# A change to a kernel

A Trainium2 kernel in raw Bass. Each change is traced through the code before it is run; then its result is given, and at the end why.

## The inputs

The reference program's inputs, by name, type and shape:

~~~text
L0_attn_x: float32 [2, 2048, 256]
L0_attn_Wq: float32 [256, 256]
L0_attn_Wk: float32 [256, 256]
L0_attn_Wv: float32 [256, 256]
L0_attn_Wu: float32 [256, 256]
L0_attn_Wo: float32 [256, 256]
L0_ffn_W_r: float32 [256, 256]
L0_ffn_W_k: float32 [256, 256]
L0_ffn_W_v: float32 [256, 256]
L0_ffn_mu_r: float32 [256]
L0_ffn_mu_k: float32 [256]
~~~

## The kernel

This version passes the check below. Parts that the changes do not touch are left out, as marked.

~~~python
from contextlib import ExitStack
import concourse.bass as bass
from concourse import mybir
F32 = mybir.dt.float32
F32R = mybir.dt.float32r
I32 = mybir.dt.int32
ALU = mybir.AluOpType
ACT = mybir.ActivationFunctionType
AX_X = mybir.AxisListType.X
P = 128
D = 256
HALVES = D // P
HEAD = 16
HEADS = D // HEAD
TILES = 4
BLOCK = TILES * P
ROW = TILES * D
BANK = 512
# ... lines 19 to 28 left out
SUMMED = ATT_W + ("v",)
FFN = [(1, b) for b in range(8)] + [(2, b) for b in range(8)]
def macaron(nc, x, w_t, mu_r, mu_k, out):
# ... lines 32 to 36 left out
    with ExitStack() as ctx:
        def sb(name, shape, dt=F32):
            return ctx.enter_context(nc.sbuf_tensor(name, shape, dt))
        def sem(name):
            return ctx.enter_context(nc.semaphore(name))
# ... lines 42 to 96 left out
        raw_ffn = silu_u[:, 4 * ROW:4 * ROW + 2 * HALVES * D].rearrange("p (n c e) -> p n c e", n=2, c=HALVES)
        raw_att = q_store[:, 3 * ROW:3 * ROW + 3 * HALVES * D].rearrange("p (n c e) -> p n c e", n=3, c=HALVES)
        gate = sb("gate", [P, 2, BANK])
        squares = sb("squares", [P, 2, BANK])
        wv = sb("wv", [P, HALVES, D])
        wo = sb("wo", [P, HALVES, D])
        raw_ffn_v = sb("raw_ffn_v", [P, HALVES, D])
        wsum = sb("wsum", [P, len(SUMMED), D])
        g_acc = sb("g_acc", [P, HALVES, D])
        kv_bd = sb("kv_bd", [P, batches, HALVES, P])
        mean_w = sb("mean_w", [P, P])
        head_t = sb("head_t", [P, heads])
        psK = ctx.enter_context(nc.psum_tensor("psK", [P, 2, BANK], F32))
        psRV = ctx.enter_context(nc.psum_tensor("psRV", [P, 2, BANK], F32))
        psA = ctx.enter_context(nc.psum_tensor("psA", [P, 2, BANK], F32))
        psX = ctx.enter_context(nc.psum_tensor("psX", [P, 2, BANK], F32))
        s_var0 = sem("s_var0")
        s_ln0 = sem("s_ln0")
        s_t0 = sem("s_t0")
        s_prev0 = sem("s_prev0")
        s_mix0 = sem("s_mix0")
        s_x0 = [sem(f"s_x0_{t}") for t in range(TILES)]
        s_x_in = [sem(f"s_x_in_{b}") for b in range(NB)]
        s_w_in = {name: sem(f"s_w_in_{name}") for name in (*FFN_W, *ATT_W, "v", "o")}
        s_mu_in = sem("s_mu_in")
        s_mu_t = sem("s_mu_t")
        s_mu = sem("s_mu")
        s_const = sem("s_const")
        s_zero = sem("s_zero")
        s_one_mu = sem("s_one_mu")
        s_wsum = sem("s_wsum")
        s_wmean = sem("s_wmean")
        s_wcen = sem("s_wcen")
        s_ffn_hi = sem("s_ffn_hi")
        s_ffn_lo = [sem(f"s_ffn_lo_{name}") for name in FFN_W]
        s_att_hi = sem("s_att_hi")
        s_att_lo = sem("s_att_lo")
        s_bnA = sem("s_bnA")
        s_aggA = sem("s_aggA")
        s_mvA = sem("s_mvA")
        s_lnA = sem("s_lnA")
        s_xn = sem("s_xn")
        s_xn0 = sem("s_xn0")
        s_tA = sem("s_tA")
        s_quads = sem("s_quads")
        s_prev = sem("s_prev")
        s_mix = sem("s_mix")
        s_halo = sem("s_halo")
        s_hi_k = sem("s_hi_k")
        s_hi_r = sem("s_hi_r")
        s_lo_k = sem("s_lo_k")
        s_lo_r = sem("s_lo_r")
        s_k = sem("s_k")
        s_relu = sem("s_relu")
        s_act_hi = sem("s_act_hi")
        s_sq = sem("s_sq")
        s_act = sem("s_act")
        s_act_lo = sem("s_act_lo")
        s_act_first = sem("s_act_first")
        s_act_12 = sem("s_act_12")
        s_act_lo_12 = sem("s_act_lo_12")
        s_r = sem("s_r")
        s_gate = sem("s_gate")
        s_v = sem("s_v")
        s_gated = sem("s_gated")
        s_x1 = sem("s_x1")
        s_x3 = sem("s_x3")
        s_bnB = sem("s_bnB")
        s_aggB = sem("s_aggB")
        s_mvB = sem("s_mvB")
        s_lnB = sem("s_lnB")
        s_tB = sem("s_tB")
        s_x2hi = sem("s_x2hi")
        s_x2lo = sem("s_x2lo")
        s_ku = sem("s_ku")
        s_kt = sem("s_kt")
        s_kt_hi = sem("s_kt_hi")
        s_kt_lo = sem("s_kt_lo")
        s_x1hi = sem("s_x1hi")
        s_x1lo = sem("s_x1lo")
        s_sig = sem("s_sig")
        s_silu = sem("s_silu")
        s_gt = sem("s_gt")
        s_gacc = sem("s_gacc")
        s_q = sem("s_q")
        s_relu_q = sem("s_relu_q")
        s_kv = sem("s_kv")
        s_kvbd = sem("s_kvbd")
        s_o = sem("s_o")
        s_squares = sem("s_squares")
        s_gu = sem("s_gu")
# ... lines 188 to 195 left out
        s_wo_hi = sem("s_wo_hi")
        s_wo_lo = sem("s_wo_lo")
        s_wo = sem("s_wo")
        s_x2 = sem("s_x2")
        s_f_last = sem("s_f_last")
        s_gated_last = sem("s_gated_last")
        s_x3_odd = sem("s_x3_odd")
        s_x3_even = sem("s_x3_even")
        s_out = sem("s_out")
        NEWTON_OPS = 8
        LAST = len(FFN) - 1
        FROM_PSUM = 13
        SHARED = 12
        def lows(n):
            return 2 * n - (n >= SHARED)
        def psum_squares(n):
            return 2 * (n - NB + 1) - (n >= SHARED)
        def row(tile, block, start=0, n=ROW):
            return tile[:, block * ROW + start:block * ROW + start + n]
        def tile_row(tile, block, t):
            return row(tile, block, t * D, D)
        def q_half(a, m):
            return row(q_store, a % HELD, m * BLOCK, BLOCK)
        def added(n):
            stage, b = FFN[n]
            return (s_x1 if stage == 1 else s_x3), 2 * (b + 1)
        def mix_part(n, rk, h):
            return 4 * (n - 1) + 2 * h + rk + 1
        def first_part(rk, g, h):
            return 4 * rk + 2 * g + h + 1
        xn_vector = {0: (0, 1, 2, 3), 1: (0, 1, 2, 3), 2: (0, 1, 2)}
        def normalized(n, t):
            vector = t in xn_vector.get(n, ())
            tiles = sorted((m, u) for m in range(n + 1) for u in range(TILES)
                           if (u in xn_vector.get(m, ())) == vector)
            return (s_xn0 if vector else s_xn), tiles.index((n, t)) + 1
        def parts(n):
            return 2 * (n - 1)
        def mix_of(n, rk, h):
            if n == 0 and rk == 1:
                return gout[:].rearrange("p t d -> p (t d)")[:, h * BLOCK:(h + 1) * BLOCK]
# ... lines 237 to 246 stand in the diff
            return 2 * n - 2 * (n in TURNED and n > TURNED[0])
        def half(g):
            return slice(g * D, (g + 1) * D)
        def first_rows(g, h):
            return (psA, psRV)[g][:, h, 0:D]
        def gate_of(n):
            if n > NB and n % 2:
                return k_tok[:].rearrange("p (g t) d -> p g (t d)", g=2)
            return gate[:]
        APART = (13, 14)
        def value_of(n):
            return psX if n in APART else psRV
        def last_of(t):
            return (psA, psK)[t % 2][:, t // 2, 0:D]
        def first_r_bank(g):
            return (psX, psRV)[g][:, 1, :]
        def mean_of(name):
            if name == "v":
                return psA[:, 1, 0:D]
            if name == "u":
                return psRV[:, 0, 0:D]
            half = ("k", "q").index(name)
            return psX[:, 0, half * D:(half + 1) * D]
        def by_head(ap):
            return ap.rearrange("p (g e) -> p g e", e=HEAD)
        def norm_half(engine, g):
            tiles = by_head(gout[:, 2 * g:2 * g + 2, :].rearrange("p t d -> p (t d)"))
            n = heads // 2
            return engine.tensor_tensor(
                tiles, tiles, head_rn[:, g * n:(g + 1) * n].unsqueeze(2).to_broadcast([P, n, HEAD]), ALU.mult)
        block = ctx.enter_context(nc.Block())
        def raw_of(i):
            return raw_ffn_v[:] if FFN_W[i] == "ffn_v" else raw_ffn[:, i, :, :]
        def weight_rows(name):
            return w_t[name].rearrange("(c p) e -> p c e", p=P)
        @block.sync
        def _(sp):
            def load_x(b):
                sp.dma_start(row(xs, b).rearrange("p (t d) -> p t d", t=TILES),
                             x[b * BLOCK:(b + 1) * BLOCK, :].rearrange("(t p) d -> p t d", p=P)
                             ).then_inc(s_x_in[b], 16)
            def store_x(b):
                sp.wait_ge(s_x3, 2 * (b + 1))
                sp.dma_start(out[b * BLOCK:(b + 1) * BLOCK, :].rearrange("(t p) d -> p t d", p=P),
                             row(xs, b).rearrange("p (t d) -> p t d", t=TILES)).then_inc(s_out, 16)
            for t in (0, 2):
                sp.dma_start(tile_row(xs, 0, t), x[t * P:(t + 1) * P, :]).then_inc(s_x0[t], 16)
            sp.dma_start(raw_ffn[:, 0, :, :], weight_rows("ffn_k")).then_inc(s_w_in["ffn_k"], 16)
            load_x(1)
            sp.dma_start(raw_ffn[:, 1, :, :], weight_rows("ffn_r")).then_inc(s_w_in["ffn_r"], 16)
            sp.dma_start(raw_att[:, 0, :, :], weight_rows("k")).then_inc(s_w_in["k"], 16)
            sp.dma_start(raw_att[:, 1, :, :], weight_rows("u")).then_inc(s_w_in["u"], 16)
            sp.dma_start(raw_ffn_v[:], weight_rows("ffn_v")).then_inc(s_w_in["ffn_v"], 16)
            sp.dma_start(raw_att[:, 2, :, :], weight_rows("q")).then_inc(s_w_in["q"], 16)
            sp.dma_start(wv[:], weight_rows("v")).then_inc(s_w_in["v"], 16)
            load_x(2)
            sp.dma_start(wo[:], weight_rows("o")).then_inc(s_w_in["o"], 16)
            for b in range(3, NB):
# ... lines 305 to 315 stand in the diff
                                     ).then_inc(s_quads, 16)
            for b in range(NB - 1):
                store_x(b)
            for t in range(TILES):
                sp.wait_ge((s_x3_even, s_x3_odd)[t % 2], t // 2 + 1)
                sp.dma_start(out[(NB - 1) * BLOCK + t * P:(NB - 1) * BLOCK + (t + 1) * P, :],
                             tile_row(xs, NB - 1, t)).then_inc(s_out, 16)
            sp.wait_ge(s_out, 16 * (NB - 1 + TILES))
        @block.gpsimd
        def _(pool):
            nc.gpsimd.memset(ident[:], 0.0).then_inc(s_const, 1)
            nc.gpsimd.memset(head_mask[:], 1.0 / HEAD).then_inc(s_const, 1)
            nc.gpsimd.memset(minus_half[:], -0.5).then_inc(s_const, 1)
            nc.gpsimd.memset(mean_w[:], 1.0 / D).then_inc(s_const, 1)
            pool.wait_ge(s_const, 4)
            nc.gpsimd.affine_select(out=ident[:], in_=ident[:], compare_op=ALU.not_equal, fill=1.0, base=0,
                                    pattern=[[-1, P]], channel_multiplier=1).then_inc(s_const, 1)
            mask = by_head(head_mask[:])
            nc.gpsimd.affine_select(out=mask, in_=mask, compare_op=ALU.is_ge, fill=0.0, base=0,
                                    pattern=[[-HEAD, P // HEAD], [0, HEAD]],
                                    channel_multiplier=1).then_inc(s_const, 1)
            pool.wait_ge(s_const, 6)
            nc.gpsimd.affine_select(out=mask, in_=mask, compare_op=ALU.is_ge, fill=0.0, base=HEAD - 1,
                                    pattern=[[HEAD, P // HEAD], [0, HEAD]],
                                    channel_multiplier=-1).then_inc(s_const, 1)
            def scales_a(n):
                pool.wait_ge(s_aggA, 4 * (n + 1))
                nc.gpsimd.tensor_scalar(var_epsA[:], meanvarA[:, :, 1], 1.0, LN_EPS, ALU.mult, ALU.add
                                        ).then_inc(s_mvA, 1)
                for t in range(TILES):
                    pool.wait_ge(*normalized(n - 1, t))
                pool.wait_ge(s_mvA, n)
                nc.gpsimd.tensor_tensor(rstdA[:], var_epsA[:], minus_half[:], ALU.pow).then_inc(s_lnA, 1)
                pool.wait_ge(s_lnA, 3 * n - 2)
                nc.gpsimd.tensor_tensor(mean_rstdA[:], meanvarA[:, :, 0], rstdA[:], ALU.mult).then_inc(s_lnA, 1)
                pool.wait_ge(s_lnA, 3 * n - 1)
                nc.gpsimd.tensor_scalar(shiftA[:], mean_rstdA[:], -1.0, 0.0, ALU.mult, ALU.add).then_inc(s_lnA, 1)
            def scales_b(a):
                pool.wait_ge(s_aggB, 4 * (a + 1))
                nc.gpsimd.tensor_scalar(var_epsB[:, a, :], meanvarB[:, :, 1], 1.0, LN_EPS, ALU.mult, ALU.add
                                        ).then_inc(s_mvB, 1)
                pool.wait_ge(s_mvB, a + 1)
                nc.gpsimd.tensor_tensor(rstdB[:, a, :], var_epsB[:, a, :], minus_half[:], ALU.pow).then_inc(s_lnB, 1)
                pool.wait_ge(s_lnB, 2 * a + 1)
                nc.gpsimd.tensor_tensor(rstd2B[:, a, :], rstdB[:, a, :], rstdB[:, a, :],
                                        ALU.mult).then_inc(s_lnB, 1)
# ... lines 362 to 376 left out
            def act_low(n, squares=True):
                if squares:
                    act_squares(n)
                for h in range(HALVES):
                    pool.wait_ge(s_sq, parts(n) + h + 1)
                    nc.gpsimd.tensor_tensor(act_lo[:, h, :], act_k[:, h, :], act_hi[:, h, :].bitcast(F32),
                                            ALU.subtract).then_inc(s_act_lo, 1)
# ... lines 384 to 389 left out
            def weight_sum(name):
                pool.wait_ge(s_w_in[name], 16)
                w = wv[:] if name == "v" else raw_att[:, ATT_W.index(name)]
                nc.gpsimd.tensor_tensor(wsum[:, SUMMED.index(name), :], w[:, 0, :], w[:, 1, :],
# ... lines 394 to 406 left out
            def norm_second(j):
                pool.wait_ge(s_rn, j + 1)
                pool.wait_ge(s_gu, 2 * j + 2)
                norm_half(nc.gpsimd, 1).then_inc(s_gn1, 1)
            def act_low_12():
                pool.wait_ge(s_act_12, 1)
                nc.gpsimd.tensor_tensor(act_lo[:, 1, :], act_k[:, 1, :], act_hi[:, 1, :].bitcast(F32),
                                        ALU.subtract).then_inc(s_act_lo_12, 1)
            def act_low2(n):
                for h in range(HALVES):
                    pool.wait_ge(s_act, 2 * (n - NB) + h + 1)
                    nc.gpsimd.tensor_tensor(act_lo[:, h, :], act_k[:, h, :], act_hi[:, h, :].bitcast(F32),
                                            ALU.subtract).then_inc(s_act_lo, 1)
            def add_ffn2(n):
                b = FFN[n][1]
                for g in range(2):
                    pool.wait_ge(s_gated, 2 * n + g + 1)
                    xb = row(xs, b, g * BANK, BANK)
                    nc.gpsimd.tensor_tensor(xb, xb, gate_of(n)[:, g, :], ALU.add).then_inc(s_x3, 1)
            def ffn_weight_low(i):
                pool.wait_ge(s_ffn_hi, i + 1)
                nc.gpsimd.tensor_tensor(ffn_lo[:, i, :, :], raw_of(i), ffn_hi[:, i, :, :].bitcast(F32),
                                        ALU.subtract).then_inc(s_ffn_lo[i], 1)
            for g in range(2):
                pool.wait_ge(s_aggA, 2 * g + 2)
                tiles = slice(2 * g, 2 * g + 2)
                nc.gpsimd.tensor_scalar(var_epsA[:, tiles], meanvarA[:, tiles, 1], 1.0, LN_EPS, ALU.mult, ALU.add
                                        ).then_inc(s_var0, 1)
                pool.wait_ge(s_var0, g + 1)
                nc.gpsimd.tensor_tensor(rstdA[:, tiles], var_epsA[:, tiles], minus_half[:, tiles],
                                        ALU.pow).then_inc(s_ln0, 1)
            weight_sum("k")
            scales_a(1)
            pool.wait_ge(*normalized(1, 3))
            weight_sum("u")
            ffn_weight_low(0)
            weight_sum("q")
            ffn_weight_low(1)
            k_low(1)
            r_low(1, (0,))
            scales_a(2)
            weights_low((0,))
            pool.wait_ge(*normalized(2, 2))
# ... lines 450 to 456 stand in the diff
                    scales_a(3)
# ... lines 458 to 465 stand in the diff
                    weight_sum("v")
# ... lines 467 to 474 stand in the diff
            x1_low(6)
            scales_a(8)
            norm_second(1)
            act_low(7)
            kt_low(6)
            scales_b(7)
            x1_low(7)
            norm_second(2)
            kt_low(7)
            scales_a(9)
            k_low(8)
            scales_a(10)
            for n in range(8, 12):
                if n > 8:
                    scales_a(n + 2)
                norm_second(n - 5)
                act_low2(n)
                if n > 8:
                    add_ffn2(n - 1)
                k_low(n + 1)
                r_low(n + 1)
            scales_a(14)
            norm_second(7)
            act_low_12()
            k_low(13)
            r_low(13)
            add_ffn2(11)
            scales_a(15)
            pool.wait_ge(s_lo_k, parts(15))
            r_low(14)
            add_ffn2(12)
            add_ffn2(13)
            pool.wait_ge(s_lo_r, 2 * (len(FFN) - 1))
            add_ffn2(14)
            for t in (0, 2):
                pool.wait_ge(s_gated_last, t + 1)
                xb = tile_row(xs, NB - 1, t)
                nc.gpsimd.tensor_tensor(xb, xb, gate_of(LAST)[:, t // 2, 0:D], ALU.add).then_inc(s_x3_even, 1)
        @block.scalar
        def _(act):
            for t in (1, 3):
# ... lines 516 to 525 left out
            def normalize(n, tiles=range(TILES)):
                b = FFN[n][1]
                act.wait_ge(s_lnA, 3 * n)
                if n > 0:
                    act.wait_ge(s_tA, turned_before(n))
                for t in tiles:
                    if t in xn_vector.get(n, ()):
                        continue
                    nc.scalar.activation(rows_of(n)[:, t, :], tile_row(xs, b, t), ACT.Identity,
                                         bias=shiftA[:, t:t + 1], scale=rstdA[:, t:t + 1]).then_inc(s_xn, 1)
# ... lines 536 to 573 left out
            def activate_k(n, halves=range(HALVES)):
                for h in halves:
# ... lines 576 to 578 left out
                    elif n > 0 and h == 0:
# ... lines 580 to 601 left out
            def sigmoid_r(n, g):
# ... lines 603 to 605 left out
                rows = first_r_bank(g) if n == 0 else psRV[:, g, :]
                nc.scalar.activation(gate_of(n)[:, g, :], rows, ACT.Sigmoid).then_inc(s_gate, 1)
# ... lines 608 to 637 left out
                for m in range(HALVES):
                    act.wait_ge(s_q, 2 * a + m + 1)
                    nc.scalar.activation(q_half(a, m), psX[:, m, :], ACT.Relu).then_inc(s_relu_q, 1)
            def square_heads(j):
                ps = psA if j < BB else psK
                for g in range(2):
                    act.wait_ge(s_o, 2 * j + g + 1)
                    if j > 0 and g == 0:
                        act.wait_ge(s_ss, 2 * j)
                    nc.scalar.activation(squares[:, g, :], ps[:, g, :], ACT.Square,
                                         scale=float(HEAD) ** -0.5).then_inc(s_squares, 1)
            def keep_g_rows(j):
                for h in range(HALVES):
                    act.wait_ge(s_tg, 2 * j + h + 1)
                    if j > 0 and h == 0:
                        act.wait_ge(s_wo, 2 * j)
                    nc.scalar.activation(g_hi[:, h, :], psX[:, h, :], ACT.Identity).then_inc(s_g, 1)
            act.wait_ge(s_zero, 1)
            nc.scalar.activation(warm[:], warm[:], ACT.Sigmoid)
            first_column(0)
            act.wait_ge(s_one_mu, 1)
            for rk in range(2):
                for g in range(2):
                    for h in range(HALVES):
                        previous_first(rk, g, h)
            ffn_weight_high(0)
            ffn_weight_high(1)
            activate_k(0)
            sigmoid_r(0, 0)
            previous(1)
            mix_high(1, 0, (0,))
            sigmoid_r(0, 1)
            mix_high(1, 0, (1,))
            mix_high(1, 1)
            att_weight_high(0)
            att_weight_high(1)
            att_weight_high(2)
            ffn_weight_high(2)
            normalize(2)
            def front(i, nxt, a):
                if i == 1:
# ... lines 679 to 692 stand in the diff
                sigmoid_r(i, 0)
                if nxt is not None:
                    mix_high(nxt, 0)
            for i in range(1, 7):
                front(i, i + 1, i - 1)
                sigmoid_u(i - 1, 0)
                sigmoid_r(i, 1)
                sigmoid_u(i - 1, 1)
                if i > 1:
                    kt_high(i - 1, 0)
                sigmoid_u(i - 1, 2)
                sigmoid_u(i - 1, 3)
                if i > 1:
                    kt_high(i - 1, 1)
# ... lines 707 to 714 stand in the diff
                if i == 2:
                    act.wait_ge(s_w_in["o"], 16)
                    nc.scalar.activation(wo_hi[:], wo[:], ACT.Identity).then_inc(s_wo_hi, 1)
                relu_q(i - 1)
            front(7, None, 6)
            normalize(8)
            sigmoid_u(6, 0)
            sigmoid_r(7, 1)
            sigmoid_u(6, 1)
            kt_high(6, 0)
            sigmoid_u(6, 2)
            sigmoid_u(6, 3)
            kt_high(6, 1)
            keep_g_rows(1)
            square_heads(2)
            relu_q(6)
            x2_high(7)
            previous(8)
            x1_high(7)
            mix_high(8, 0)
            sigmoid_u(7, 0)
            sigmoid_u(7, 1)
            kt_high(7, 0)
            sigmoid_u(7, 2)
            sigmoid_u(7, 3)
            kt_high(7, 1)
            keep_g_rows(2)
            mix_high(8, 1)
            square_heads(3)
            relu_q(7)
            normalize(9)
            for n in range(8, 12):
                j = n - 5
                activate_k2(n)
                sigmoid_r(n, 0)
                sigmoid_r(n, 1)
                previous(n + 1, (0,))
                keep_g_rows(j)
                previous(n + 1, (1,))
                square_heads(j + 1)
                mix_high(n + 1, 0)
                mix_high(n + 1, 1)
                if n + 2 < 14:
                    normalize(n + 2)
# ... lines 759 to 765 left out
            normalize(14)
# ... lines 767 to 773 left out
            normalize(15)
# ... lines 775 to 784 left out
        def _(dve):
# ... lines 786 to 791 left out
            def center_weight(name, means):
                dve.wait_ge(s_wmean, means)
                w = wv[:] if name == "v" else raw_att[:, ATT_W.index(name)]
                nc.vector.tensor_tensor(w, w, mean_of(name).unsqueeze(1).to_broadcast([P, HALVES, D]),
                                        ALU.subtract).then_inc(s_wcen, 1)
            def bn_rows(n, tiles):
                stage, b = FFN[n]
                if n > 0 and 0 in tiles:
                    dve.wait_ge(s_aggA, 4 * n)
                if stage == 2:
                    dve.wait_ge(s_x2, 2 * (b + 1))
                elif b > 0:
                    dve.wait_ge(s_x_in[b], 16)
                for t in tiles:
                    if n == 0:
                        dve.wait_ge(s_x0[t], 16)
                    nc.vector.bn_stats(statsA[:, t, :], tile_row(xs, b, t)).then_inc(s_bnA, 1)
            def bn_all(n, tiles=range(TILES)):
                if n > 0:
                    if n > 1:
                        dve.wait_ge(s_lnA, 3 * (n - 1))
                    else:
                        dve.wait_ge(s_var0, 2)
                for t in tiles:
                    dve.wait_ge(s_bnA, 4 * n + t + 1)
                    nc.vector.bn_aggr(meanvarA[:, t, :], statsA[:, t, :]).then_inc(s_aggA, 1)
            def stats_a(n):
                bn_rows(n, range(TILES))
                bn_all(n)
            def stats_b(a):
                dve.wait_ge(s_x1, 2 * (a + 1))
                if a > 0:
                    dve.wait_ge(s_mvB, a)
                for t in range(TILES):
                    nc.vector.bn_stats(statsB[:, t, :], tile_row(xs, a, t)).then_inc(s_bnB, 1)
                for t in range(TILES):
                    dve.wait_ge(s_bnB, 4 * a + t + 1)
                    nc.vector.bn_aggr(meanvarB[:, t, :], statsB[:, t, :]).then_inc(s_aggB, 1)
            def mix_one(n, rk, h):
                dve.wait_ge(s_prev, prev_part(n, 1, h))
                m = mix[:, rk, h, :]
                nc.vector.scalar_tensor_tensor(out=m, in0=psA[:, h, :], scalar=mu[:, rk, h:h + 1], in1=m,
                                               op0=ALU.mult, op1=ALU.add).then_inc(s_mix, 1)
            def turn(n, free=()):
                for s, v in free:
# ... lines 837 to 843 stand in the diff
            def mix_first(rk, g, h):
                dve.wait_ge(s_prev0, first_part(rk, g, h) + 2)
                m = mix_of(0, rk, h)[:, half(g)]
                nc.vector.scalar_tensor_tensor(out=m, in0=first_rows(g, h), scalar=mu[:, rk, h:h + 1], in1=m,
                                               op0=ALU.mult, op1=ALU.add).then_inc(s_mix0, 1)
            def next_column(n):
                last_rows = psRV[:, :, D - 1] if n == 0 else psA[:, :, BLOCK - 1]
                nc.vector.tensor_tensor(halo[:, FFN[n][0], :, :], one_mu[:],
                                        last_rows.unsqueeze(1).to_broadcast([P, 2, HALVES]),
                                        ALU.mult).then_inc(s_halo, 1)
            def mix_current(n, halves=range(HALVES)):
                for h in halves:
                    for rk in range(2):
                        mix_one(n, rk, h)
                if HALVES - 1 in halves:
                    next_column(n)
            def r_low(n, halves=range(HALVES)):
                for h in halves:
                    dve.wait_ge(s_hi_r, parts(n) + h + 1)
                    nc.vector.tensor_tensor(mix_r_lo[:, h, :], mix[:, 1, h, :], mix_r_hi[:, h, :].bitcast(F32),
                                            ALU.subtract).then_inc(s_lo_r, 1)
            def k_low(n):
                dve.wait_ge(s_lo_k, parts(n))
                for h in range(HALVES):
                    dve.wait_ge(s_hi_k, parts(n) + h + 1)
                    nc.vector.tensor_tensor(mix_k_lo[:, h, :], mix[:, 0, h, :], mix_k_hi[:, h, :].bitcast(F32),
                                            ALU.subtract).then_inc(s_lo_k, 1)
            def mix_k_first(n):
                for rk, h in ((0, 0), (1, 0), (0, 1)):
                    mix_one(n, rk, h)
                k_low(n)
                mix_one(n, 1, 1)
                next_column(n)
            def act_low2(n, halves=range(HALVES)):
                for h in halves:
                    dve.wait_ge(s_act_hi, parts(n) + h + 1)
                    nc.vector.scalar_tensor_tensor(out=psK[:, h, :], in0=psK[:, h, :], scalar=0.0, in1=act_k[:, h, :],
                                                   op0=ALU.max, op1=ALU.mult).then_inc(s_act, 1)
                    dve.wait_ge(s_act, psum_squares(n - 1) + h + 1)
                    nc.vector.tensor_tensor(act_lo[:, h, :], psK[:, h, :], act_hi[:, h, :].bitcast(F32),
                                            ALU.subtract).then_inc(s_act_lo, 1)
# ... lines 885 to 927 left out
            def gate_heads(j):
                ps = psA if j < BB else psK
                for g in range(2):
# ... lines 931 to 933 left out
                    nc.vector.tensor_tensor(gout[:, 2 * g:2 * g + 2, :].rearrange("p t d -> p (t d)"), ps[:, g, :],
                                            row(silu_u, j % HELD, g * BANK, BANK), ALU.mult).then_inc(s_gu, 1)
            def head_sums(j, g):
                n = heads // 2
                nc.vector.tensor_reduce(head_ss[:, g * n:(g + 1) * n], by_head(squares[:, g, :]),
                                        AX_X, ALU.add).then_inc(s_ss, 1)
            def head_norms(j, summed=False):
                if not summed:
                    for g in range(2):
                        head_sums(j, g)
                dve.wait_ge(s_ss, 2 * (j + 1))
                step = [0]
                def then(ins):
                    step[0] += 1
                    ins.then_inc(s_newton, 1)
                    dve.wait_ge(s_newton, j * NEWTON_OPS + step[0])
                ss = head_ss[:].rearrange("p (t h) -> p t h", t=TILES)
                guard = var_epsB[:, j, :].unsqueeze(2).to_broadcast([P, TILES, HEADS])
                then(nc.vector.scalar_tensor_tensor(out=ss, in0=guard, scalar=NORM_EPS ** 2, in1=ss,
                                                    op0=ALU.mult, op1=ALU.max))
                then(nc.vector.tensor_scalar(head_y[:].bitcast(I32), head_ss[:].bitcast(I32), -0.5,
                                             float(RSQRT_MAGIC), ALU.mult, ALU.add))
                if j > 0:
                    dve.wait_ge(s_gn1, j)
                then(nc.vector.tensor_tensor(head_t[:], head_y[:], head_y[:], ALU.mult))
                then(nc.vector.scalar_tensor_tensor(out=head_t[:], in0=head_t[:], scalar=-0.5 * STEP_SCALE,
                                                    in1=head_ss[:], op0=ALU.mult, op1=ALU.mult))
                then(nc.vector.scalar_tensor_tensor(out=head_y[:], in0=head_t[:], scalar=1.5 * STEP_SCALE,
                                                    in1=head_y[:], op0=ALU.add, op1=ALU.mult))
                then(nc.vector.tensor_tensor(head_t[:], head_y[:], head_y[:], ALU.mult))
                then(nc.vector.tensor_tensor(head_t[:], head_t[:], head_ss[:], ALU.mult))
                then(nc.vector.scalar_tensor_tensor(out=head_t[:], in0=head_t[:], scalar=CUBIC_B, in1=head_t[:],
                                                    op0=ALU.add, op1=ALU.mult))
                nc.vector.scalar_tensor_tensor(out=head_rn[:], in0=head_t[:], scalar=CUBIC_C, in1=head_y[:],
                                               op0=ALU.add, op1=ALU.mult).then_inc(s_rn, 1)
                assert step[0] == NEWTON_OPS
                dve.wait_ge(s_rn, j + 1)
                norm_half(nc.vector, 0).then_inc(s_gn0, 1)
# ... lines 972 to 1002 left out
            dve.wait_ge(s_mu_t, 1)
            mu_cols = psK[:, 0, 0:2 * HALVES].rearrange("p (h r) -> p h r", r=2)
            nc.vector.tensor_scalar(one_mu[:].rearrange("p r h -> p h r"), mu_cols, -1.0, 1.0,
                                    ALU.mult, ALU.add).then_inc(s_one_mu, 1)
            nc.vector.tensor_copy(mu[:].rearrange("p r h -> p h r"), mu_cols).then_inc(s_mu, 1)
            normalize_some(0, (2, 3))
            dve.wait_ge(s_mu, 1)
            for g in range(2):
                for h in range(HALVES):
                    mix_first(0, g, h)
            bn_rows(1, range(TILES))
            bn_all(1)
            for g in range(2):
                for h in range(HALVES):
                    mix_first(1, g, h)
            next_column(0)
            normalize_some(1)
            center_weight("k", 1)
            center_weight("u", 2)
            mix_current(1)
            center_weight("q", 3)
            stats_a(2)
            gate_ffn(0, 0)
            gate_ffn(0, 1)
            add_ffn1(0, 0)
            add_ffn1(0, 1)
            normalize_some(2)
            r_low(1, (1,))
            x2_low(0)
            stats_b(0)
            ffn_weight_low(2)
            def projections(a, n=None):
                for t in range(TILES):
                    if n is not None:
                        bn_rows(n, (t,))
                    silu(a, t)
            for i in range(1, 7):
                if i == 2:
                    stats_a(4)
                if 3 <= i <= 5:
                    turn(i + 1, {4: [(s_wcen, 4)], 5: [(s_kvbd, 1)]}.get(i, ()))
                if i > 1:
# ... lines 1045 to 1050 stand in the diff
                projections(i - 1, i + 3 if 2 <= i <= 4 else None)
                if i == 6:
                    g_low(0)
                gate_ffn(i, 0)
                add_ffn1(i, 0)
                gate_ffn(i, 1)
                add_ffn1(i, 1)
                if i == 6:
                    add_attention(0)
                stats_b(i)
                if 2 <= i <= 4:
                    bn_all(i + 3)
                r_low(i + 1)
                if i == 3:
                    center_weight("v", 4)
                keep_g(i - 1)
                if i == 4:
                    mask_kv(0)
                if i == 6:
# ... lines 1070 to 1076 stand in the diff
            for g in range(2):
                gate_ffn(7, g)
                add_ffn1(7, g)
            add_attention(1)
            stats_b(7)
            gate_heads(2)
            head_norms(2)
            x2_low(7)
            keep_g(6)
            mix_current(8)
            stats_a(9)
            projections(7)
            g_low(2)
            gate_heads(3)
            add_attention(2)
            keep_g(7)
            r_low(8)
            stats_a(10)
            mask_kv(1)
            for n in range(8, 12):
                j = n - 5
                if n > 8:
                    gate_ffn(n - 1, 0)
                    gate_ffn(n - 1, 1)
                    for g in range(2):
                        add_attention(j - 1, (g,))
                        head_sums(j, g)
                    stats_a(n + 2)
                head_norms(j, n > 8)
                mix_current(n + 1, (0,))
                g_low(j)
                mix_current(n + 1, (1,))
                gate_heads(j + 1)
            gate_ffn(11, 0)
            gate_ffn(11, 1)
            for g in range(2):
                add_attention(6, (g,))
                head_sums(7, g)
            stats_a(14)
            head_norms(7, True)
            act_low2(12, (0,))
            mix_current(13, (0,))
# ... lines 1119 to 1138 left out
        def _(pe):
# ... lines 1140 to 1145 left out
            def transpose_a(n, free=()):
                if n > 0:
                    pe.wait_ge(s_halo, n + 1)
                for s, v in free:
                    pe.wait_ge(s, v)
                for h in range(HALVES):
                    for t in range(TILES):
                        if h == 0:
                            pe.wait_ge(*normalized(n, t))
                        last = nc.tensor.transpose(psA[:, h, tok(t)], xn[:, t, h * P:(h + 1) * P], ident[:])
                    last.then_inc(s_tA, 1)
            def ffn_k(n, free=()):
# ... lines 1158 to 1178 left out
                elif n in (14, LAST):
# ... lines 1180 to 1216 left out
            def ffn_v(n):
                if n == LAST:
                    pe.wait_ge(s_halo, n + 2)
                for t, c in v_steps(n):
# ... lines 1221 to 1223 left out
                    elif n == APART[1] and t % 2 == 0 and c == 0:
                        pe.wait_ge(s_gated, 2 * n - 1 + t // 2)
                    elif n != LAST and t % 2 == 0 and c == 0:
# ... lines 1227 to 1237 left out
                    elif t == 0:
# ... lines 1239 to 1243 left out
                    elif t % 2 and c == HALVES - 1:
# ... lines 1245 to 1269 left out
            def gram(a):
# ... lines 1271 to 1273 left out
                for f in range(HALVES):
                    for t in range(TILES):
# ... lines 1276 to 1284 left out
                        rows = slice(t * D + f * P, t * D + (f + 1) * P)
                        last = product(dst, x1_hi[:, rows], x1_lo[:, rows], k_hi[:, t, :], k_lo[:, t, :],
# ... lines 1287 to 1338 left out
            def weight_mean(name):
# ... lines 1340 to 1343 left out
                nc.tensor.matmul(mean_of(name), mean_w[:], wsum[:, n, :], start=True, stop=True).then_inc(s_wmean, 1)
# ... lines 1345 to 1363 left out
            weight_mean("k")
            pe.wait_ge(s_w_in["ffn_r"], 16)
            first_r(0)
            transpose_a(1)
            weight_mean("u")
            first_r(1)
            pe.wait_ge(s_wcen, 1)
            weight_mean("q")
            pe.wait_ge(s_wcen, 2)
            pe.wait_ge(s_w_in["ffn_v"], 16)
            ffn_v(0)
            pe.wait_ge(s_ffn_lo[0], 1)
            ffn_k(1, [(s_relu, 2)])
            pe.wait_ge(s_wcen, 3)
            transpose_b(0)
            transpose_a(2)
            pe.wait_ge(s_ffn_lo[1], 1)
            ffn_r(1)
            pe.wait_ge(s_att_lo, 3)
            k_and_u(0)
            pe.wait_ge(s_ffn_lo[2], 1)
            ffn_v(1)
            gram(0)
            q_of(0, (s_silu, 2))
            for i in range(2, 5):
                ffn_k(i, [(s_gacc, i - 1)])
                transpose_b(i - 1)
                ffn_r(i)
                k_and_u(i - 1)
                ffn_v(i)
                if i == 3:
                    weight_mean("v")
                gram(i - 1)
                q_of(i - 1, (s_silu, 4 * (i - 1) + 2))
            kv(0, [(s_halo, 7)])
            ffn_k(5, [(s_gacc, 4)])
            transpose_b(4)
            ffn_r(5)
            k_and_u(4)
            ffn_v(5)
            gram(4)
# ... lines 1405 to 1411 stand in the diff
            transpose_g(0, [(s_silu, 22)])
            ffn_v(6)
            project_out(0)
            gram(5)
            attend(1, [(s_halo, 9)])
            q_of(5, (s_x2, 2))
            ffn_k(7, [(s_gacc, 6)])
            transpose_b(6)
            ffn_r(7)
            k_and_u(6)
            transpose_g(1, [(s_silu, 26)])
            ffn_v(7)
            project_out(1)
            attend(2, [(s_gu, 4)])
            q_of(6, (s_x2, 4))
            transpose_a(8, [(s_gu, 6)])
            transpose_b(7)
            gram(6)
            k_and_u(7)
            attend(3, [(s_halo, 10)])
            transpose_g(2, [(s_silu, 30)])
            gram(7)
            project_out(2)
            q_of(7, (s_x2, 6))
            kv(1, [(s_gated, 16)])
            for n in range(8, 12):
                j = n - 5
                ffn_k(n, [(s_gacc, 8)] if n == 8 else [(s_gu, 2 * (j + 1))])
                if n == 8:
                    pe.wait_ge(s_kvbd, 2)
                ffn_r(n)
                transpose_a(n + 1, [(s_gu, 8)])
                transpose_g(j, [(s_relu_q, 16)] if n == 8 else [(s_x2, 2 * j)])
                attend(j + 1, [(s_relu, 2 * (n + 1))])
                ffn_v(n)
                project_out(j)
            ffn_k(12, [(s_gu, 16)])
            ffn_r(12)
            transpose_a(13)
            transpose_g(7, [(s_x2, 14)])
            ffn_v(12)
# ... lines 1453 to 1484 left out
~~~

## The check

Each version is built for the chip and then run in the instruction-level simulator with its race detector on. The run must end, and the outputs must be finite and agree with the reference within bounds. A version can fail by a data race, a semaphore race, a deadlock, NaN or inf, wrong values, a read of memory that it has not written, or a refusal by the build. The simulator fills memory that was never written with NaN and refuses most reads of bytes that still belong to an earlier tile. The race detector takes semaphore waits and drains, with what follows from them, as order. Queue order serves between TensorE's matmuls and transposes, except in the row-tile case below; on another engine it does not order a compute instruction's write after an earlier compute instruction's read, whatever the distance. It also counts as data races, when nothing orders them, two engines on one PSUM bank and 32-partition quadrant, reads included; two matmuls from different row tiles of one tiling mode into one bank and quadrant; and two Pool instructions in which different Q7 cores both read or both write the same 16 partitions, the cores being counted from each operand's start partition. A wait on an engine's compute instruction covers its earlier compute instructions. Most reads of SBUF or PSUM bytes last written under another tensor's name are refused, padding included.

## Change 1, to the kernel above

~~~diff
--- before.py
+++ after.py
@@ -237,10 +237,12 @@
             return mix[:, rk, h, :]
         def prev_part(n, rk, h):
             return mix_part(n, rk, h) + n
-        TURNED = range(3, 7)
+        TURNED = range(3, 8)
         QUAD = 32
         QUADS = P // QUAD
-        quads = squares[:].rearrange("p g e -> p (g e)")
+        def quads_of(n):
+            return (squares[:].rearrange("p g e -> p (g e)") if n < 7
+                    else wsum[:].rearrange("p n e -> p (n e)"))
         def rows_of(n):
             return gout if n in TURNED and n % 2 == 0 else xn
         def turned_before(n):
@@ -305,11 +307,13 @@
                 load_x(b)
             for n in TURNED:
                 sp.wait_ge(*normalized(n, TILES - 1))
-                if n > TURNED[0]:
+                if n == 7:
+                    sp.wait_ge(s_wmean, 4)
+                elif n > TURNED[0]:
                     sp.wait_ge(s_tA, 2 * n)
                 for j in range(QUADS):
                     for i in range(QUADS):
-                        rows = quads[j * QUAD:(j + 1) * QUAD, i * D:(i + 1) * D]
+                        rows = quads_of(n)[j * QUAD:(j + 1) * QUAD, i * D:(i + 1) * D]
                         sp.dma_start(rows.rearrange("c (th f) -> c th f", f=QUAD),
                                      rows_of(n)[i * QUAD:(i + 1) * QUAD, :, :].rearrange(
                                          "c t (h j f) -> c (t h) j f", h=HALVES, j=QUADS)[:, :, j, :]
@@ -450,7 +454,7 @@
             weights_low((1, 2))
             scales_b(0)
             for i in range(1, 6):
-                if 2 <= i <= 4:
+                if i > 1:
                     scales_a(i + 2)
                 act_low(i)
                 if i == 1:
@@ -458,8 +462,6 @@
                 k_low(i + 1)
                 if i > 1:
                     kt_low(i - 1)
-                if i == 5:
-                    scales_a(7)
                 scales_b(i)
                 x1_low(i)
                 if i == 1:
@@ -467,8 +469,8 @@
                 if i == 2:
                     pool.wait_ge(s_wo_hi, 1)
                     nc.gpsimd.tensor_tensor(wo_lo[:], wo[:], wo_hi[:].bitcast(F32), ALU.subtract).then_inc(s_wo_lo, 1)
+            act_low(6)
             norm_second(0)
-            act_low(6)
             k_low(7)
             kt_low(5)
             scales_b(6)
@@ -679,14 +681,14 @@
                     x2_high(a)
                     activate_k(i)
                 else:
-                    if i in (3, 4):
+                    if i in (3, 4, 5):
                         normalize(i + 2, (0, 1))
                     activate_k(i, (0,))
                     x2_high(a)
                     activate_k(i, (1,))
                     if i == 2:
                         normalize(4)
-                    elif i < 5:
+                    elif i < 6:
                         normalize(i + 2, (2, 3))
                 if nxt is not None:
                     previous(nxt)
@@ -707,8 +709,8 @@
                 if i == 6:
                     keep_g_rows(0)
                 mix_high(i + 1, 1)
-                if i in (1, 5):
-                    normalize(i + 2)
+                if i == 1:
+                    normalize(3)
                 if i >= 5:
                     square_heads(i - 5)
                 x1_high(i)
@@ -837,7 +839,7 @@
                     dve.wait_ge(s, v)
                 dve.wait_ge(s_halo, n + 1)
                 dve.wait_ge(s_quads, 16 * QUADS * QUADS * (n - TURNED[0] + 1))
-                blocks = quads.rearrange("p (i t h f) -> p h t i f", i=QUADS, t=TILES, h=HALVES)
+                blocks = quads_of(n).rearrange("p (i t h f) -> p h t i f", i=QUADS, t=TILES, h=HALVES)
                 for h in range(HALVES):
                     nc.vector.transpose(psA[:, h, :].rearrange("p (t i c) -> p t i c", t=TILES, i=QUADS),
                                         blocks[:, h, :, :, :]).then_inc(s_tA, 1)
@@ -1045,6 +1047,8 @@
                     x2_low(i - 1)
                 if i == 2:
                     turn(3)
+                if i == 6:
+                    head_norms(0, True)
                 mix_current(i + 1)
                 if i == 1:
                     stats_a(3)
@@ -1070,7 +1074,12 @@
                     stats_a(8)
                 if i >= 5:
                     gate_heads(i - 5)
-                    head_norms(i - 5)
+                if i == 5:
+                    for g in range(2):
+                        head_sums(0, g)
+                    turn(7, [(s_gu, 2)])
+                elif i == 6:
+                    head_norms(1)
             x2_low(6)
             projections(6)
             g_low(1)
@@ -1405,7 +1414,6 @@
             attend(0, [(s_halo, 8)])
             q_of(4, (s_silu, 18))
             ffn_k(6, [(s_gacc, 5)])
-            transpose_a(7, [(s_gu, 2)])
             transpose_b(5)
             ffn_r(6)
             k_and_u(5)
~~~

### Trace

1. The diff, in order.
- `TURNED` becomes `range(3, 8)`, so n=7 joins. `quads` becomes `quads_of(n)`: `squares` below 7, `wsum` at 7.
- SP: for n=7 the wait `s_tA >= 2*n` is replaced by `s_wmean >= 4`; 16 DMAs go into `wsum`, each +16 on `s_quads`.
- Pool: `scales_a(7)` moves to the start of i=5; `act_low(6)` now precedes `norm_second(0)`.
- ACT: `normalize(7)` moves into `front(5)`, split (0,1) and (2,3).
- DVE: `turn` reads `quads_of(n)`. `head_norms(0)` is split: sums at the end of i=5, the rest in i=6 before `mix_current(7)`. `turn(7, [(s_gu, 2)])` is added at the end of i=5.
- PE: `transpose_a(7, [(s_gu, 2)])` is removed.

2. Shape of `wsum`. `raw_att` has three ATT weights, so `SUMMED` has four names and `wsum` is [128, 4, 256], 1024 columns. `i * D:(i + 1) * D` for i=0..3 covers 0..1023, and the 16 DMAs fill all four partition groups. `turn(7)` reads nothing unwritten, and the name written is the name read. It is fp32 SBUF into PSUM, legal as for the other turns.

3. Is `wsum` still wanted when the DMAs write it? Pool writes it in `weight_sum` (k, u, q, v); PE reads it in `weight_mean`, each +1 on `s_wmean`. The fourth is "v" at PE i=3. `s_wmean >= 4` therefore orders both the Pool writes and the PE reads before the DMAs.

4. Does `normalize(7)` overwrite live rows? `rows_of(7)` is `xn` (odd). `turned_before(7)` is now 14-2=12, which means turns 0..5 are done. The last reader of `xn` is the DMA set of n=5, and `turn(5)` waited for `s_quads` 16*16*3=768 before its increments. n=6 lives in `gout`. `normalize(8)` waits for 16, which includes `turn(7)`. Closed.

5. Does `turn(7)` overwrite live `psA`? `attend(0)` fills it and `gate_heads(0)` reads it, as does `square_heads(0)` on ACT. The wait `s_gu >= 2` covers `gate_heads(0)`. Lines 931-933 inside `gate_heads` are left out. The removed PE transpose relied on the same count, and the bare `tensor_reduce` of `squares` that follows needs the ACT squares ordered there; the rest is not visible.

6. Waits lost on PE: `normalized(7, t)`, `s_halo >= 8`, `s_gu >= 2`. `attend(0, [(s_halo, 8)])` still holds the halo count earlier in the queue. The next printed `psA` user, `attend(1, [(s_halo, 9)])`, waits for `next_column(7)`, which follows `turn(7)` and `mix_current(7)` on DVE. No hole shows.

7. Deadlock? `scales_a(7)` needs `s_aggA >= 32`: `bn_all(7)` is DVE i=4. It needs `normalized(6, t)`: ACT i=4. `normalize(7)` needs `s_lnA >= 21` and `s_tA >= 12`, the latter from `turn(5)` at DVE i=4. `turn(7)` needs SP, which has only `s_wmean` and ACT's rows to wait for. Pool's `norm_second(0)` needs `s_rn >= 1` from DVE i=6; `head_norms(0)` has no `s_gn1` wait at j=0, and `head_norms(1)` needs `s_gn1 >= 1`, after `act_low(6)`, whose input comes through `ffn_k(6)` and `s_gacc` 5. No cycle appears in the printed lines.

8. Split norms: `square_heads(1)` waits for `s_ss >= 2`, raised by the two `head_sums(0, g)`; `head_ss` is next written by `head_sums(1, g)`, after `head_norms(0, True)`. Closed by `dve.wait_ge(s_rn, j + 1)` inside it.

9. `s_quads`. Thresholds in `turn`: n=3 256, n=4 512, n=5 768, n=6 1024, n=7 1280. The semaphore is shared by every set. For n=4, 5, 6 SP waits `s_tA >= 2*n`, which is `turn(n-1)` complete, so the older set has been fully waited for before any newer increment starts. For n=7 that would be 14, `turn(6)`; the new `if n == 7` branch takes its place. Does something else order set 7 behind `turn(6)`?

10. SP's remaining wait is `normalized(7, 3)`. ACT's order in `front(5)` is `normalize(7, (0, 1))`, `activate_k(5, (0,))`, `x2_high(4)`, `activate_k(5, (1,))`, `normalize(7, (2, 3))`, and only then `previous(6)`, the consumer of `turn(6)`'s result. `normalize(7)` itself asks for `s_tA >= 12`, not 14. `activate_k(5)` rests on `ffn_k(5, [(s_gacc, 4)])` and mix 5, DVE i=4 work; `x2_high(4)` rests on `transpose_b(4)`, also fed by i=4. `turn(6)` opens DVE i=5, behind `s_kvbd >= 1`. Some waits of these helpers are left out, yet their printed inputs all lie before `turn(6)`.

11. Does SP's own queue order the increments? Set 6 is issued first, but the Trainium skill's DMA page states that completion is not FIFO per issuing engine, and that with two DMAs in flight on one semaphore a wait can be passed by the later one's early engine completions. So 768 plus part of set 6 plus part of set 7 can reach 1024 while some of set 6 is still landing in `squares`. `turn(6)`'s wait can be met by differing increments. The separate buffer `wsum` protects the bytes of set 7 but not the count.

12. Consequence: `turn(6)` may read `squares` before set 6 lands, a data hazard that follows from the semaphore one. The count itself is the first thing at fault: set 7's increments are unordered with the wait for 1024.

13. Weighing: buffers, slots and cycles check out in the printed lines. The one open place is `sp.wait_ge(s_wmean, 4)` standing where `s_tA >= 14` would stand, with `s_quads` shared. The forecast is a semaphore race on `s_quads` at `turn(6)`'s wait. The doubt left is an unseen wait in an ACT helper, or a detector that takes one queue's DMA increments as ordered.

Verdict before the run: it fails with a semaphore race (chance of passing: 24 in 100).

### Result

The version failed with a semaphore race.

~~~text
SemaphoreRace: SP (I-142) increments semaphore 147:s_quads from 1024 to 1040 and is not ordered after DVE (I-2187)'s wait for it >= 1024, which can be met by SP (I-124) (incremented it to 784), SP (I-125) (incremented it to 800), SP (I-126) (incremented it to 816), SP (I-127) (incremented it to 832), SP (I-128) (incremented it to 848), SP (I-129) (incremented it to 864), SP (I-130) (incremented it to 880), SP (I-131) (incremented it to 896), SP (I-132) (incremented it to 912), SP (I-133) (incremented it to 928), SP (I-134) (incremented it to 944), SP (I-135) (incremented it to 960), SP (I-136) (incremented it to 976), SP (I-137) (incremented it to 992), SP (I-138) (incremented it to 1008), SP (I-139) (incremented it to 1024) and also by SP (I-125) (incremented it to 800), SP (I-126) (incremented it to 816), SP (I-127) (incremented it to 832), SP (I-128) (incremented it to 848), SP (I-129
~~~

## Trying a fix

Step 11 found it: SP I-142 belongs to set 7, I-124 to I-139 to set 6, and DVE I-2187 is the 1024 wait in `turn(6)`; the message is cut. A separate semaphore for set 7 supplies distinct counts; waiting for `s_tA` 14 would undo the early transfer.

~~~diff
--- before.py
+++ after.py
@@ -140,4 +140,5 @@
         s_tA = sem("s_tA")
         s_quads = sem("s_quads")
+        s_quads_w = sem("s_quads_w")
         s_prev = sem("s_prev")
         s_mix = sem("s_mix")
@@ -244,4 +245,8 @@
             return (squares[:].rearrange("p g e -> p (g e)") if n < 7
                     else wsum[:].rearrange("p n e -> p (n e)"))
+        def quads_landed(n):
+            if n == 7:
+                return s_quads_w, 16 * QUADS * QUADS
+            return s_quads, 16 * QUADS * QUADS * (n - TURNED[0] + 1)
         def rows_of(n):
             return gout if n in TURNED and n % 2 == 0 else xn
@@ -318,5 +323,5 @@
                                      rows_of(n)[i * QUAD:(i + 1) * QUAD, :, :].rearrange(
                                          "c t (h j f) -> c (t h) j f", h=HALVES, j=QUADS)[:, :, j, :]
-                                     ).then_inc(s_quads, 16)
+                                     ).then_inc(quads_landed(n)[0], 16)
             for b in range(NB - 1):
                 store_x(b)
@@ -839,5 +844,5 @@
                     dve.wait_ge(s, v)
                 dve.wait_ge(s_halo, n + 1)
-                dve.wait_ge(s_quads, 16 * QUADS * QUADS * (n - TURNED[0] + 1))
+                dve.wait_ge(*quads_landed(n))
                 blocks = quads_of(n).rearrange("p (i t h f) -> p h t i f", i=QUADS, t=TILES, h=HALVES)
                 for h in range(HALVES):
~~~

Sets 3 to 6 keep `s_quads` up to 1024, each set held behind the earlier turn, and set 7 alone raises `s_quads_w` to the 256 that `turn(7)` awaits. No increment of set 7 can then meet the wait of `turn(6)`. One more semaphore should fit. The main risk is a second fault around `psA` or `squares`, where waits in `gate_heads` are left out; it weighs less than the cure. Chance of passing: 84 in 100.

The patched version passed the check.

The run confirms that set 7 on `s_quads_w` no longer races with the wait in `turn(6)`; the patched version was not run on a chip. The patch cures the fault, leaves SP's waits as they were and gives up one semaphore. "waiting for `s_tA` 14 would undo the early transfer" is too strong: set 7 could still land between `turn(6)` and `turn(7)`, so SP's wait was another place to mend, though that was not run.

## Why change 1 failed

A wait on a shared DMA semaphore is sound only if the next set's increments are ordered after that wait, or after the increments it counted. Before the change, `sp.wait_ge(s_tA, 2 * n)` kept every set after the first behind the finished previous turn; for set 7 the change put `s_wmean` there, which does not order it after the wait in `turn(6)`. The message reports that the order after the wait is missing and that differing increments can meet the wait. The Trainium skill's DMA page agrees, with stale data observed on trn2 in one test program. `turn(6)` could read unlanded `squares`, so a chip is exposed to harm.

The trace in hindsight. The forecast before the first run was right. Steps 9 to 11 decided it, and they hold. Step 5 rested on lines 931-933, and step 10 partly on left-out helper waits. The result settles the doubt in step 13: no unseen ACT wait orders set 7, and the detector does not take one queue's DMA increments as ordered. The patched version settles, for the simulator, the doubts over `psA`, `wsum` and the cycles. Step 8 is wrong in one detail: `head_ss` is next written inside `head_norms(0, True)`, by the operation with `out=ss`, and not first by `head_sums(1, g)`. That write follows the wait `dve.wait_ge(s_ss, 2 * (j + 1))`, so the slip does no harm.

To carry over. When a wait that kept successive DMA sets apart is removed or replaced, even for a set with its own buffer, check that the set also has its own completion semaphore, or that its increments are still ordered after the earlier set's wait or after the increments which that wait counted.
